# Moving the adjacency count check off the block-building path, and splitting the layer-0 epilogue between VectorE and ScalarE

A Trainium2 kernel in raw Bass, reviewed for correctness before it was run.

## The reference

~~~python
import numpy as np
import jax
import jax.numpy as jnp
def _softmax(x, axis=-1):
    return jax.nn.softmax(x, axis=axis)
def _gelu(x):
    return jax.nn.gelu(x, approximate=True)
def _silu(x):
    return jax.nn.silu(x)
def _sigmoid(x):
    return jax.nn.sigmoid(x)
def _layernorm(x, axis=-1, eps=1e-05):
    m = jnp.mean(x, axis=axis, keepdims=True)
    v = jnp.var(x, axis=axis, keepdims=True)
    return (x - m) / jnp.sqrt(v + eps)
def _scatter_add(tgt, idx, src, axis=0):
    return tgt.at[idx].add(src)
def _segment_sum(src, seg, n):
    return jax.ops.segment_sum(src, seg, n)
kernel_name = 'mk_gnn_resnorm_d2_gnn_r32_9b8321'
def setup_inputs(seed: int=0):
    np.random.seed(seed)
    _w = jnp.asarray
    def _rec_inputs():
        import jax
        import jax.numpy as jnp
        _gk = jax.random.key(seed)
        x = -0.0003713 + 1 * jax.random.normal(jax.random.fold_in(_gk, 1), (3125, 128), jnp.float32)
        _s = jax.random.randint(jax.random.fold_in(_gk, 2), (50000,), 0, 3125, jnp.int32)
        _d = jax.random.randint(jax.random.fold_in(_gk, 3), (50000,), 0, 3125, jnp.int32)
        _loop = jnp.arange(3125, dtype=jnp.int32)
        src = jnp.concatenate([_s, _d, _loop])
        dst = jnp.concatenate([_d, _s, _loop])
        _o = jnp.argsort(dst, stable=True)
        src = src[_o]
        dst = dst[_o]
        edge_type_8 = jax.random.randint(jax.random.fold_in(_gk, 13), (103125,), 0, 8, jnp.int32)
        edge_weight = jax.random.uniform(jax.random.fold_in(_gk, 14), (103125,), jnp.float32, 0.0, 1)
        return (x, src, dst, edge_type_8, edge_weight)
    x, src, dst, edge_type_8, edge_weight = _rec_inputs()
    def _L0_gnn_setup():
        import jax, jax.numpy as jnp
        import numpy as np
        N = 3125
        E = 50000
        D = 128
        L = 3
        OUT = 128
        key = jax.random.key(seed)
        ks = jax.random.split(key, 6)
        x = jax.random.normal(ks[0], (N, D), dtype=jnp.float32)
        edge_index = jax.random.randint(ks[1], (2, E), 0, N, dtype=jnp.int64)
        s = 1.0 / np.sqrt(D)
        conv_w = jax.random.normal(ks[2], (L, D, D), dtype=jnp.float32) * s
        conv_b = jax.random.normal(ks[3], (L, D), dtype=jnp.float32) * 0.01
        lin_w = jax.random.normal(ks[4], (OUT, D * (L + 1)), dtype=jnp.float32) * (1.0 / np.sqrt(D * (L + 1)))
        lin_b = jax.random.normal(ks[5], (OUT,), dtype=jnp.float32) * 0.01
        return {'x': x, 'edge_index': edge_index, 'conv_w': conv_w, 'conv_b': conv_b, 'lin_w': lin_w, 'lin_b': lin_b}
    _L0_gnn_all = _L0_gnn_setup()
    _L0_gnn_in = {k: v for k, v in _L0_gnn_all.items() if k in ('conv_w', 'conv_b', 'lin_w', 'lin_b')}
    del _L0_gnn_all
    def _L1_gnn_setup():
        import jax, jax.numpy as jnp
        import numpy as np
        N_NODES = 50000
        N_EDGES = 25000
        N_RELS = 8
        N_BASES = 4
        IN_FEAT = 128
        OUT_FEAT = 128
        key = jax.random.key(seed)
        k = jax.random.split(key, 7)
        x = jax.random.normal(k[0], (N_NODES, IN_FEAT), dtype=jnp.float32)
        edge_norm = jax.random.uniform(k[1], (N_EDGES,), dtype=jnp.float32)
        bases = jax.random.normal(k[2], (N_BASES, IN_FEAT, OUT_FEAT), dtype=jnp.float32) * 0.05
        w_comp = jax.random.normal(k[3], (N_RELS, N_BASES), dtype=jnp.float32)
        edge_src = jax.random.randint(k[4], (N_EDGES,), 0, N_NODES, dtype=jnp.int32)
        edge_dst = jax.random.randint(k[5], (N_EDGES,), 0, N_NODES, dtype=jnp.int32)
        edge_type = jax.random.randint(k[6], (N_EDGES,), 0, N_RELS, dtype=jnp.int32)
        return {'x': x, 'edge_norm': edge_norm, 'bases': bases, 'w_comp': w_comp, 'edge_src': edge_src, 'edge_dst': edge_dst, 'edge_type': edge_type}
    _L1_gnn_all = _L1_gnn_setup()
    _L1_gnn_in = {k: v for k, v in _L1_gnn_all.items() if k in ('bases', 'w_comp')}
    del _L1_gnn_all
    return {'x': x, 'src': src, 'dst': dst, 'edge_type_8': edge_type_8, 'edge_weight': edge_weight, 'L0_gnn_conv_w': _L0_gnn_in['conv_w'], 'L0_gnn_conv_b': _L0_gnn_in['conv_b'], 'L0_gnn_lin_w': _L0_gnn_in['lin_w'], 'L0_gnn_lin_b': _L0_gnn_in['lin_b'], 'L1_gnn_bases': _L1_gnn_in['bases'], 'L1_gnn_w_comp': _L1_gnn_in['w_comp']}
def reference(x, src, dst, edge_type_8, edge_weight, L0_gnn_conv_w, L0_gnn_conv_b, L0_gnn_lin_w, L0_gnn_lin_b, L1_gnn_bases, L1_gnn_w_comp):
    import jax
    import jax.numpy as jnp
    def _L0_gnn_ref(x, edge_index, conv_w, conv_b, lin_w, lin_b):
        import jax, jax.numpy as jnp
        import numpy as np
        N = 3125
        E = 50000
        D = 128
        L = 3
        OUT = 128
        n = x.shape[0]
        loop = jnp.arange(n, dtype=edge_index.dtype)
        src = jnp.concatenate([edge_index[0], loop])
        dst = jnp.concatenate([edge_index[1], loop])
        deg = jax.ops.segment_sum(jnp.ones_like(src, dtype=x.dtype), dst, num_segments=n)
        dinv = jnp.where(deg > 0, jax.lax.rsqrt(deg), 0.0)
        norm = (dinv[src] * dinv[dst])[:, None]
        def gcn_conv(h, W, b):
            hw = h @ W.T
            msg = hw[src] * norm
            agg = jax.ops.segment_sum(msg, dst, num_segments=n)
            return agg + b
        h_list = [x]
        for l in range(conv_w.shape[0]):
            h = jax.nn.elu(gcn_conv(h_list[l], conv_w[l], conv_b[l]))
            h = h + h_list[l]
            h_list.append(h)
        node_repr = jnp.concatenate(h_list, axis=1)
        return node_repr @ lin_w.T + lin_b
    def _L1_gnn_ref(x, edge_norm, bases, w_comp, edge_src, edge_dst, edge_type):
        import jax, jax.numpy as jnp
        import numpy as np
        N_NODES = 50000
        N_EDGES = 25000
        N_RELS = 8
        N_BASES = 4
        IN_FEAT = 128
        OUT_FEAT = 128
        N = x.shape[0]
        R = w_comp.shape[0]
        W = jnp.einsum('rb,bio->rio', w_comp, bases)
        msg = x[edge_src] * edge_norm[:, None]
        seg = edge_type * N + edge_dst
        agg = jax.ops.segment_sum(msg, seg, num_segments=R * N)
        agg = agg.reshape(R, N, -1)
        out = jnp.einsum('rni,rio->no', agg, W)
        return out
    edge_index = jnp.stack([src, dst])
    x = _layernorm(x + _L0_gnn_ref(x, edge_index, L0_gnn_conv_w, L0_gnn_conv_b, L0_gnn_lin_w, L0_gnn_lin_b), axis=-1)
    x = _layernorm(x + _L1_gnn_ref(x, edge_weight, L1_gnn_bases, L1_gnn_w_comp, src, dst, edge_type_8), axis=-1)
    return x
_drawn_inputs = setup_inputs
def setup_inputs(seed=0):
    import zlib
    import numpy as np
    out = dict(_drawn_inputs(seed))
    spreads = {}
    factors = {'L0_gnn_conv_b': 3.571, 'L0_gnn_lin_b': 3.657}
    for name, (base, spread) in spreads.items():
        noise = np.random.default_rng([zlib.crc32(name.encode()), seed]).standard_normal(out[name].shape)
        drawn = base * np.exp(spread * noise) if base else spread * noise
        out[name] = jnp.asarray(drawn.astype(out[name].dtype))
    for name, factor in factors.items():
        out[name] = (out[name] * factor).astype(out[name].dtype)
    return out
~~~

## The kernel before

This version passed the check below.

Parts that the change does not touch are left out, as marked.

~~~python
import concourse.bass as bass
from concourse import mybir
from contextlib import ExitStack
def build_program(nc, x, src, dst, etype, eweight, conv_w, conv_b, lin_w, lin_b, bases, w_comp, out):
    fp32, bf16 = mybir.dt.float32, mybir.dt.bfloat16
    i32, u32 = mybir.dt.int32, mybir.dt.uint32
    ALU = mybir.AluOpType
    ACT = mybir.ActivationFunctionType
    AX = mybir.AxisListType
    ds = bass.ds
    P = 128
    N, D = x.shape
    E = src.shape[0]
    LAYERS = conv_w.shape[0]
    RELS, NB = w_comp.shape
    BLK = 125
    NBLK = N // BLK
    ROWL = E // BLK
    TILES = -(-E // P)
    TPB = 33
    BT = 3
    TB = TPB // BT
    AHEAD = 4
    GB = [0, 12, 24, TPB]
    DN = 80
    DH = 15
    SN = N - DN * DH
    NCHK = -(-SN // P)
    LNODES = SN - P * (NCHK - 1)
    LTILES = -(-(LNODES * TPB) // P) + 6
    TS = TPB * (NCHK - 1) + LTILES
    PG = -(-DH * DN // (2 * P))
    PAIRS = P * PG
    DC = TS + TS % 2
    EC = DC + PAIRS
    QD = DN // 8
    STEP = [2 * QD * j // TPB for j in range(TPB + 1)]
    CODES = 2 * NBLK
    assert NCHK == DH + 1 and DN == 8 * QD and PAIRS == (DH + 1) * DN // 2
    PADN = 4095
    assert N == NBLK * BLK and E == ROWL * BLK and 0 < LNODES <= P
    BW = 5
    QW = BW * NBLK
    WIN = 256
    WUSE = WIN - 1
    UB = 5
    NBUK = UB * P
    SSTEP = 165
    NSMP = E // SSTEP // BLK
    GRP = 4
    GN = GRP * BW
    NGRP = -(-(N // BW) // GRP)
    CH = 480
    GPC = CH // GN
    NCH = -(-N // CH)
    LASTG = NGRP - GPC * (NCH - 1)
    CW = [CH] * (NCH - 1) + [N - CH * (NCH - 1)]
    SW = [CH] * (NCH - 1) + [LASTG * GN]
    COFF = [CH * NBLK * c for c in range(NCH)]
    ADJ = COFF[-1] + NBLK * SW[-1]
    UBT = 4
    NUB = -(-NBLK // UBT)
    LAG = 4
    WN = 48
    WBACK = 21
    LO = [P * j // TPB - WBACK for j in range(TPB)]
    AT = WBACK
    ABOVE = P - WBACK
    SPLIT = (P * BT) * 7 // TPB - WBACK
    HB = 7
    SPILL = LO[TPB - 1] + WN - P
    MAGIC = 12582912.0
    EPS = 1e-5
    BIG = 6 * P
    TAILR = TILES - BIG
    LEFT = E - (TILES - 1) * P
    ctx = ExitStack()
    with ctx:
        def sb(name, shape, dt):
            return ctx.enter_context(nc.sbuf_tensor(name, shape, dt))
        def sem(name):
            return ctx.enter_context(nc.semaphore(name))
        ps = ctx.enter_context(nc.psum_tensor("ps", [P, 8, 512], fp32))
# ... lines 84 to 103 left out
        adj = arena[:, ADJ // 2:ADJ].bitcast(mybir.dt.float8e5)
        def carve(byte, cols, dt, size):
            return arena[:, byte // 2:(byte + cols * size) // 2].bitcast(dt)
        dstP = carve(0, ROWL, i32, 4)
# ... lines 108 to 112 left out
        EW = UB * WIN
# ... lines 114 to 122 left out
        RAW = 7 * P
# ... lines 124 to 134 left out
        SLOTS = 4
        uflat = arena[:, 50304 // 2:(50304 + 7168 + 16384) // 2]
        sT = [uflat[:, 1280 * a:1280 * (a + 1)] for a in range(2)]
        identb = arena[:, 47616 // 2:47616 // 2 + P]
        totals = carve(47872, 4, fp32, 4)
        flagf = carve(47904, 4, fp32, 4)
        degc = sb("degc", [P, UB, BW], fp32)
        nstart = sb("nstart", [P, UB, BW], fp32)
        wposf = sb("wposf", [P, PG], fp32)
        wpos = sb("wpos", [P, PG], u32)
        excess = sb("excess", [P, 1], fp32)
        minus7 = sb("minus7", [P, 1], fp32)
        OHC = 2 * P * GRP * 2
        hot = [[uflat[:, 3584 + OHC * (2 * s + a):3584 + OHC * (2 * s + a + 1)].rearrange("p (j v t) -> p j v t", v=P, t=2)
                for a in range(2)] for s in range(SLOTS // 2)]
        iota_v = uflat[:, 2560:2560 + 2 * P].rearrange("p (v t) -> p v t", t=2)
        over = uflat[:, 2560 + 2 * P:2560 + 2 * P + 2 * NGRP].bitcast(fp32)
        above = [arena[:, 74000 // 2 + 500 * s:74000 // 2 + 500 * (s + 1)] for s in range(SLOTS)]
        h_old = [carve(at, N, fp32, 4) for at in (0, 60544, 48000)]
        srcI = carve(12544, TS, u32, 4)
        dl = carve(14560, TS, fp32, 4)
        nloD = carve(16576, PAIRS, fp32, 4)
        coefS = carve(19136, NB * DC, fp32, 4).rearrange("p (b t) -> p b t", b=NB)
        tyE = carve(27200, EC, fp32, 4)
        wE = carve(31776, EC, fp32, 4)
        linbB = carve(36352, D, fp32, 4)
        nodeD = carve(36864, PAIRS, fp32, 4)
        dstD = carve(39424, PAIRS, fp32, 4)
        RAWD = (48000, 50560, 41984, 44544)
        rawD = [carve(RAWD[a], PAIRS, dt, 4).rearrange("p (g e) -> p g e", g=PG) for a, dt in enumerate((i32, i32, i32, fp32))]
        rawDf = [carve(RAWD[a], PAIRS, fp32, 4).rearrange("p (g e) -> p g e", g=PG) for a in range(4)]
        insD = carve(78592, PAIRS, fp32, 4)
        srcHi = carve(81152, PAIRS, fp32, 4)
        sD = [carve(at, DN * NB * NBLK, fp32, 4).rearrange("p (m n) -> p m n", n=DN) for at in (27200, 59200)]
        coefD = carve(91200, NB * PAIRS, fp32, 4).rearrange("p (b t) -> p b t", b=NB)
        hiD = carve(101440, PAIRS, fp32, 4)
# ... lines 171 to 192 left out
        MS = 4
# ... lines 194 to 215 left out
        table_d = nc.dram_tensor("table_scratch", [N, D], fp32, kind="Internal").ap()
        dinv_d = nc.dram_tensor("dinv_scratch", [NBUK * BW], fp32, kind="Internal").ap()
        start_d = nc.dram_tensor("start_scratch", [NBUK * BW], fp32, kind="Internal").ap()
        edge_d = [nc.dram_tensor(f"edge_scratch{a}", [P, TILES], dt, kind="Internal").ap()
                  for a, dt in enumerate((fp32, u32, fp32, fp32, fp32))]
        h_d = [nc.dram_tensor(f"h_scratch{l}", [P, N], fp32, kind="Internal").ap() for l in range(LAYERS)]
        x1_d = nc.dram_tensor("x1_scratch", [N, D], fp32, kind="Internal").ap()
# ... lines 223 to 248 left out
        s_tot = sem("totals_ready")
        s_totp = sem("totals_summed")
        s_hot = sem("onehots_ready")
        s_blk = sem("bucket_blocks_ready")
        s_adj = sem("adjacency_written")
        s_w = sem("hw_ready")
        s_uf = sem("u_scaled")
        s_hi = sem("u_part0")
        s_r1 = sem("u_rest1")
        s_mid = sem("u_part1")
        s_u = sem("u_ready")
        s_agg = sem("aggregated")
        s_rd = sem("aggregate_read")
        s_exp = sem("exp_ready")
        s_h = sem("h_ready")
        s_hs = sem("h_stored")
        s_back = [sem(f"reloaded{r}") for r in range(6)]
        s_xb = sem("x_plus_bias")
        s_lin = sem("lin_ready")
        s_var = sem("variance_ready")
        s_std = sem("std_ready")
        s_shift = sem("shift_ready")
        s_x1 = sem("x1_ready")
        s_x1d = sem("x1_stored")
        s_x1r = sem("x1_rows_loaded")
        s_iw = sem("places_in_psum")
        s_st = sem("node_starts_ready")
        s_std_d = sem("node_starts_stored")
        s_stl = sem("window_starts_loaded")
        s_wpos = sem("window_starts_known")
        s_wraw = sem("node_windows_loaded")
# ... lines 280 to 339 left out
        NJ = 2 + 8 + NCH + 6
# ... lines 341 to 345 left out
        def three(a):
            bank = 1 if a < 2 else 5
            return ps[:, bank:bank + 3, 2 * P * (a % 2):2 * P * (a % 2) + 2 * P]
        def agg_bank(l, c):
            return c % 3 if l == 0 else c % 5
        block = ctx.enter_context(nc.Block())
        GC = UBT * BLK
        GW = [min(N, GC * (c + 1)) - GC * c for c in range(NUB)]
        PASSES = 1 + LAYERS + NB
        def general_sp(sp):
            sp.wait_ge(s_x1d, 16 * NUB)
            sp.wait_ge(s_zero, 4)
            sp.dma_start(hT[:, :], h_d[0]).then_inc(e_ld, 16)
            for t, a in ((g_dst, 4), (g_src, 1), (g_w, 3), (g_ty, 2)):
                sp.dma_start(t[:, :], edge_d[a]).then_inc(e_ld, 16)
# ... lines 361 to 389 left out
        def general_act(act):
# ... lines 391 to 394 left out
            for l in range(LAYERS):
                for c in range(NUB):
                    act.wait_ge(e_min, NUB * l + c + 1)
                    nc.scalar.activation(work[:, 1, 0:GW[c]], work[:, 1, 0:GW[c]], ACT.Exp).then_inc(e_exp, 1)
            for r in range(2):
                act.wait_ge(e_var, r + 1)
                nc.scalar.activation(g_std[0:BLK, 0:NBLK], g_mv[0:BLK, :, 1], ACT.Sqrt, bias=epst[0:BLK, 0:1]).then_inc(e_std, 1)
        def general_dve(dve, link):
            V = nc.vector
            dve.wait_ge(e_ld, 16 * 8)
            dve.wait_ge(e_io, 3)
            for r in range(RELS):
                link(V.scalar_tensor_tensor(g_relw[:, :], g_ty[:, :], float(r), g_w[:, :], ALU.is_equal, ALU.mult))
                for b in range(NB):
# ... lines 409 to 411 left out
                    else:
                        link(V.scalar_tensor_tensor(g_coef[:, :, b], g_relw[:, :], k, g_coef[:, :, b], ALU.mult, ALU.add))
            def onehots(p):
                with dve.Fori(0, TILES) as t:
                    dve.wait_ge(e_mm, t + ((TILES + 1) * p + 1))
# ... lines 417 to 425 left out
            dve.wait_ge(e_sq, NUB)
            V.reciprocal(dinv_all[:, :], dinv_all[:, :]).then_inc(e_dinv, 1)
            dve.wait_ge(e_dinv, 1)
            for l in range(LAYERS):
                link(V.tensor_copy(g_h[l][:, :], hT[:, :]))
                V.tensor_tensor(g_hs[:, :], hT[:, :], dinv_all[:, :], ALU.mult).then_inc(e_hs, 1)
                for j in range(NUB):
                    b0, nb = blocks_of(j)[0], len(blocks_of(j))
# ... lines 434 to 438 left out
                for c in range(NUB):
# ... lines 440 to 442 left out
                    link(V.tensor_tensor(z, ps[:, c, 0:w], dinv_all[:, at:at + w], ALU.mult))
                    V.tensor_scalar(m, z, bias, 0.0, ALU.add, ALU.min).then_inc(e_min, 1)
                    link(V.tensor_scalar(z, z, bias, 0.0, ALU.add, ALU.max))
                    link(V.tensor_tensor(h, h, z, ALU.add))
# ... lines 447 to 481 left out
        def general_pe(pe):
            T = nc.tensor
# ... lines 484 to 538 left out
        def _(sp):
# ... lines 540 to 542 left out
            with nc.allow_non_contiguous_dma(reason="three short columns"):
                sp.dma_start(convb[:, :], conv_b.rearrange("l d -> d l")).then_inc(s_wl, 16)
            sp.dma_start(compB[:, :], w_comp.rearrange("(o r) b -> o (r b)", o=1).broadcast_to([P, RELS * NB])).then_inc(s_wl, 16)
            sp.dma_start(xst[0:BLK], x.rearrange("(s p) d -> p s d", p=BLK)).then_inc(s_x, 16)
# ... lines 547 to 560 left out
            with nc.allow_non_contiguous_dma(reason="a column per row block"):
                sp.dma_start(dinv_col[0:BLK, :], dinv_d[0:N].rearrange("(s p) -> p s", p=BLK)).then_inc(s_dinvl, 16)
            sp.dma_start(dinv_all[:, :], dinv_d[0:N].rearrange("(o n) -> o n", o=1).broadcast_to([P, N])).then_inc(s_dinva, 16)
            sp.wait_ge(s_std_d, 16)
            G1 = PG - 1
# ... lines 566 to 573 left out
            sp.wait_ge(s_tot, 2)
            sp.dma_start(h_d[0], hT[:, :]).then_inc(s_hs, 16)
            sp.dma_start(h_old[0], hT[:, :]).then_inc(s_hs, 16)
            A0 = NCH * (LAYERS - 1)
            sp.wait_ge(s_edst, 80)
# ... lines 579 to 583 left out
            for l in range(1, LAYERS):
                sp.wait_ge(s_h, NCH * l)
                if l == LAYERS - 1:
                    sp.wait_ge(s_wjob, 2)
                sp.dma_start(h_old[l], hT[:, :]).then_inc(s_hs, 16)
            sp.wait_ge(s_agg, A0 + 4)
            sp.dma_start(xb[0:BLK], x.rearrange("(s p) d -> p s d", p=BLK)).then_inc(s_back[4], 16)
            sp.dma_start(basesS[:, :, :], bases.rearrange("b i o -> i b o")).then_inc(s_back[4], 16)
# ... lines 592 to 595 left out
            FULL = P * (NCHK - 1)
# ... lines 597 to 621 left out
        def _(pool):
# ... lines 623 to 631 left out
            nc.gpsimd.memset(epst[:, :], EPS).then_inc(s_const, 1)
            nc.gpsimd.memset(minus7[:, :], -7.0).then_inc(s_const, 1)
            nc.gpsimd.memset(dwin[:, :, WUSE:WIN], 0).then_inc(s_const, 1)
            nc.gpsimd.memset(ewin[:, :, WUSE:WIN], 0).then_inc(s_const, 1)
# ... lines 636 to 660 left out
            pool.wait_ge(s_wpos, 1)
            pool.wait_ge(s_agg, NCH + 1)
            flat = [a.rearrange("(n o) -> n o", o=1) for a in (dst, src, etype, eweight)]
            for a in range(4):
# ... lines 665 to 668 left out
            for a in range(3):
                nc.gpsimd.tensor_copy(rawDf[a][:, :, :], rawD[a][:, :, :]).then_inc(s_wflt, 1)
            pool.wait_ge(s_agg, NCH * (LAYERS - 1) + 5)
            nc.gpsimd.iota(iota_w[:, :], pattern=[[1, CODES]], base=0, channel_multiplier=0, allow_small_or_imprecise_dtypes=True).then_inc(s_zero, 1)
            nc.gpsimd.memset(carry[:, :, :], 0.0).then_inc(s_zero, 1)
            pool.wait_ge(s_agg, NCH * (LAYERS - 1) + 6)
            nc.gpsimd.iota(iota_l[:, :], pattern=[[1, BLK]], base=0, channel_multiplier=0, allow_small_or_imprecise_dtypes=True).then_inc(s_zero, 1)
            nc.gpsimd.memset(zeros[:, :], 0.0).then_inc(s_zero, 1)
# ... lines 677 to 691 left out
        def _(act):
            n = 0
            def take(dest, rows, cols):
                nonlocal n
                act.wait_ge(s_job, n + 1)
                nc.scalar.copy(dest, ps[0:rows, n % 7, 0:cols]).then_inc(s_ev, 1)
                n += 1
            take(wT[:, :, :].rearrange("p l d -> p (l d)"), P, LAYERS * D)
# ... lines 700 to 703 left out
            for a in range(3):
                act.wait_ge(s_raw[a], 48)
                nc.scalar.copy(rawf[a][:, 0:6, :], raws[a][:, 0:6, :]).then_inc(s_rawf, 1)
                nc.scalar.copy(rawf[a][0:TAILR, 6, :], raws[a][0:TAILR, 6, :]).then_inc(s_rawf, 1)
            for a in range(4):
                take(edgeT[a][:, 0:512], P, 512)
                take(edgeT[a][:, 512:TILES], P, TILES - 512)
            for q in range(3):
                for a in range(2):
# ... lines 713 to 715 left out
                    for bb in range(nb):
                        ins = nc.scalar.copy(o[:, bb, :, :], ps[:, n % 7, 256 * bb:256 * bb + 256].rearrange("p (h g) -> p h g", h=2))
                        if bb == nb - 1:
                            ins.then_inc(s_ev, 1)
                        else:
                            ins.then_inc(s_ach, 1)
                    n += 1
            act.wait_ge(s_deg, 1)
            nc.scalar.activation(deg[:, :, :], deg[:, :, :], ACT.Sqrt, bias=onesf[:, 0:1]).then_inc(s_sq, 1)
            act.wait_ge(s_const, 6)
            act.wait_ge(s_ev, NJ)
            act.wait_ge(s_dl, 1)
            def write_block(c, i, slot):
                region = adj[:, COFF[c]:COFF[c] + NBLK * SW[c]].rearrange("p (s n) -> p s n", s=NBLK)
                k = GPC * c + 2 * i + slot
                act.wait_ge(s_blk, k + 1)
                at = i * (2 * GN) + slot * GN
                nc.scalar.copy(region[:, :, at:at + GN], ps[:, 3 + k % SLOTS, 0:GN * NBLK].rearrange("p (n s) -> p s n", s=NBLK), saturate=False).then_inc(s_ach, 1)
                counts = ps[:, 3 + k % SLOTS, 0:GN * NBLK]
                nc.scalar.activation(above[k % SLOTS], counts, ACT.Relu, bias=minus7[:, 0:1], accum_out=over[:, k:k + 1]).then_inc(s_adj, 1)
            def parts(l, t):
                if t < NUB:
                    b0, nb = blocks_of(t)[0], len(blocks_of(t))
                    act.wait_ge(s_uf, NUB * l + t + 1)
                    nc.scalar.copy(u[0:BLK, b0:b0 + nb, 0, :], work[0:BLK, t % 3, 0:nb * D].rearrange("p (s d) -> p s d", d=D)).then_inc(s_hi, 1)
                if 0 < t <= NUB:
                    b0, nb = blocks_of(t - 1)[0], len(blocks_of(t - 1))
                    act.wait_ge(s_r1, NUB * l + t)
                    nc.scalar.copy(u[0:BLK, b0:b0 + nb, 1, :], work[0:BLK, (t - 1) % 3, 0:nb * D].rearrange("p (s d) -> p s d", d=D)).then_inc(s_mid, 1)
            def exps(l, c):
                act.wait_ge(s_rd, 2 * NCH * l + 2 * c + 2)
                nc.scalar.activation(work[:, 1, 0:CW[c]], work[:, 1, 0:CW[c]], ACT.Exp).then_inc(s_exp, 1)
            for i in range(GPC // 2):
                for slot in range(2):
                    write_block(0, i, slot)
                if i >= LAG:
                    parts(0, i - LAG)
            act.wait_ge(s_edst, 80)
            for c in range(1, NCH):
                for slot in range(2):
                    write_block(c, 0, slot)
                if c >= 2:
                    exps(0, c - 2)
                for i in range(1, (GPC if c < NCH - 1 else LASTG) // 2):
                    for slot in range(2):
                        write_block(c, i, slot)
            write_block(NCH - 1, LASTG // 2, 0)
            for c in (NCH - 2, NCH - 1):
                exps(0, c)
            for l in range(1, LAYERS):
                for t in range(NUB + 1):
                    parts(l, t)
                if l == LAYERS - 1:
                    for a, o in enumerate((dstD, nloD, tyE[:, DC:EC], wE[:, DC:EC])):
                        act.wait_ge(s_wjob, a // 2 * 2 + 2)
                        nc.scalar.copy(o[:, 0:4 * P].rearrange("p (k n) -> p k n", k=2), three(a)[:, 0:2, :]).then_inc(s_ach, 1)
                        nc.scalar.copy(o[:, 4 * P:PAIRS], three(a)[:, 2, 0:P]).then_inc(s_wev, 1)
                for c in range(NCH):
                    exps(l, c)
            for j in range(NUB + 1):
                if j < NUB:
                    b0, nb = blocks_of(j)[0], len(blocks_of(j))
                    act.wait_ge(s_var, j + 1)
                    nc.scalar.activation(rstd[0:BLK, b0:b0 + nb], mv[0:BLK, b0:b0 + nb, 1], ACT.Sqrt, bias=epst[0:BLK, 0:1]).then_inc(s_std, 1)
                if j > 0:
                    b0, nb = blocks_of(j - 1)[0], len(blocks_of(j - 1))
                    act.wait_ge(s_shift, j)
                    for q in range(b0, b0 + nb):
                        ins = nc.scalar.activation(xb[0:BLK, q, :], xb[0:BLK, q, :], ACT.Identity, bias=shift[0:BLK, q:q + 1], scale=rstd[0:BLK, q:q + 1])
                        ins.then_inc(s_x1, 1) if q == b0 + nb - 1 else ins.then_inc(s_ach, 1)
            act.wait_ge(s_flag, 1)
            covered = act.value_load(flag[0:1, 0:1], min_val=0, max_val=1)
            with act.If(covered == 1):
                act.wait_ge(s_zero, 4)
                nc.scalar.copy(ps[:, 4, 0:CODES], iota_w[:, :]).then_inc(s_iw, 1)
                def onehots(c, k):
                    for i in range(4):
                        ins = nc.scalar.activation(hotD[:, k % 2, i, :], iota_l[:, :], ACT.Abs, bias=nloD[:, ds(c * (4 * QD) + (4 * k + i), 1)])
                        if i == 3:
                            ins.then_inc(s_abs, 1)
                        else:
                            ins.then_inc(s_ach, 1)
                    act.wait_ge(s_abs, c * QD + (k + 1))
                    hq = hotD[:, k % 2, :, :].rearrange("p i v -> p (i v)")
                    nc.scalar.activation(hq, hq, ACT.Relu, bias=onesf[:, 0:1], scale=-1.0).then_inc(s_ho, 1)
                def evict(c, k, half):
                    for w in range(2):
                        act.wait_ge(s_sb, c * (2 * QD) + (2 * k + w + 1))
                        at = 8 * k + 4 * w
                        o = sD[half][0:BLK, :, at:at + 4].rearrange("p m (n t) -> p m n t", t=2)
                        nc.scalar.copy(o, ps[0:BLK, 6 + w, 0:2 * NB * CODES].rearrange("p (n m t) -> p m n t", n=2, t=2)).then_inc(s_se, 1)
                def root(c):
                    act.wait_ge(s_fv, c + 1)
                    nc.scalar.activation(fst[:, 8:9], fst[:, 7:8], ACT.Sqrt, bias=epst[:, 0:1]).then_inc(s_fs, 1)
                def root_dense(h):
                    act.wait_ge(s_dv, h + 1)
                    nc.scalar.activation(fstD[0:DN, 8:9], fstD[0:DN, 7:8], ACT.Sqrt, bias=epst[0:DN, 0:1]).then_inc(s_dsq, 1)
                def copy_dense(h):
                    act.wait_ge(s_dp, h + 1)
                    nc.scalar.copy(aggD[:, :, :].rearrange("p b n -> p (b n)"), ps[:, 5, 0:NB * DN]).then_inc(s_da, 1)
                def chunk(c, rank, half, following=True):
                    for k in range(QD):
                        if k == 0 and rank >= 2:
# ... lines 819 to 845 left out
        def _(dve):
            chain = [0]
            def link(ins):
                chain[0] = chain[0] + 1
                ins.then_inc(s_vch, 1)
                dve.wait_ge(s_vch, chain[0])
            def rolled(lo, hi, links, body):
                start = chain[0]
                with dve.Fori(lo, hi) as i:
# ... lines 855 to 857 left out
            V = nc.vector
# ... lines 859 to 894 left out
            V.scalar_tensor_tensor(baseT[:, 0:TS], dlT[:, 0:TS], float(WN), inT[:, 0:TS], ALU.is_lt, ALU.mult,
                                   accum_out=totals[:, 1:2]).then_inc(s_dl, 1)
            dve.wait_ge(s_ev, NJ)
            for k in range(BW + 1):
                V.tensor_scalar(less[:, k, :], sT[1][:, :], float(NBLK * k), None, ALU.is_lt).then_inc(s_below, 1)
            def degrees():
# ... lines 901 to 903 left out
                link(V.memset(totals[:, 2:4], 0.0))
                V.tensor_reduce(totals[:, 0:1], deg[:, :, :], AX.XY, ALU.add).then_inc(s_tot, 1)
                dve.wait_ge(s_tot, 1)
                link(V.tensor_copy(degc[:, :, :], deg[:, :, :]))
# ... lines 908 to 921 left out
            BANK0 = [0, 1, 2, 7, 0, 1, 2]
            def onehots(k, pair, first, groups=2):
                if not first:
                    dve.wait_ge(s_blk, k - (SLOTS - 2))
                for a in range(2):
                    w = (P, QW)[a]
# ... lines 928 to 939 left out
            def parts(l):
                for t in range(NUB + 2):
                    if t < NUB:
                        scaled(l, t)
                    if 1 <= t <= NUB:
                        q = t - 1
                        b0, nb = blocks_of(q)[0], len(blocks_of(q))
                        dve.wait_ge(s_hi, NUB * l + q + 1)
                        wk = work[0:BLK, q % 3, 0:nb * D].rearrange("p (s d) -> p s d", d=D)
                        V.tensor_tensor(wk, wk, u[0:BLK, b0:b0 + nb, 0, :], ALU.subtract).then_inc(s_r1, 1)
                    if t >= 2:
                        q = t - 2
                        b0, nb = blocks_of(q)[0], len(blocks_of(q))
                        dve.wait_ge(s_mid, NUB * l + q + 1)
                        wk = work[0:BLK, q % 3, 0:nb * D].rearrange("p (s d) -> p s d", d=D)
                        V.tensor_tensor(u[0:BLK, b0:b0 + nb, 2, :], wk, u[0:BLK, b0:b0 + nb, 1, :], ALU.subtract).then_inc(s_u, 1)
                dve.wait_ge(s_u, NUB * l + NUB)
            def post(l, c):
                w, at = CW[c], CH * c
                z, m = work[:, 0, 0:w], work[:, 1, 0:w]
                h = hT[:, at:at + w]
                b = convb[:, ds(l, 1)]
                dve.wait_ge(s_agg, NCH * l + c + 1)
                V.tensor_tensor(z, ps[:, agg_bank(l, c), 0:w], dinv_all[:, at:at + w], ALU.mult).then_inc(s_rd, 1)
                dve.wait_ge(s_rd, 2 * NCH * l + 2 * c + 1)
                V.tensor_scalar(m, z, b, 0.0, ALU.add, ALU.min).then_inc(s_rd, 1)
                dve.wait_ge(s_rd, 2 * NCH * l + 2 * c + 2)
                link(V.tensor_scalar(z, z, b, 0.0, ALU.add, ALU.max))
                link(V.tensor_tensor(h, h, z, ALU.add))
                dve.wait_ge(s_exp, NCH * l + c + 1)
                V.scalar_tensor_tensor(h, m, -1.0, h, ALU.add, ALU.add).then_inc(s_h, 1)
                dve.wait_ge(s_h, NCH * l + c + 1)
            def relation(r, dense):
                lo, n, coef = (DC, PAIRS, coefD) if dense else (0, DC, coefS)
# ... lines 974 to 988 left out
            def windows():
# ... lines 990 to 998 left out
                link(V.scalar_tensor_tensor(nloD[:, :], srcHi[:, :], float(BLK), nloD[:, :], ALU.mult, ALU.subtract))
                link(V.tensor_tensor(totals[:, 1:2], totals[:, 1:2], totals[:, 3:4], ALU.add))
            for i in range(GPC // 2):
                onehots(2 * i, i % 2, i < 2)
                if i == 0:
                    degrees()
                if i == 1:
                    roots()
                    starts()
                if i == LAG:
                    dve.wait_ge(s_dinvl, 16)
                if LAG <= i < NUB + LAG:
                    scaled(0, i - LAG)
            dve.wait_ge(s_u, NUB)
            for c in range(1, NCH):
                for pair in range(2):
                    onehots(GPC * c + 2 * pair, pair, False)
                if c == 2:
                    dve.wait_ge(s_hs, 32)
                    dve.wait_ge(s_dinva, 16)
                if c >= 2:
                    post(0, c - 2)
                if c == 4:
                    dve.wait_ge(s_stl, 112)
                    link(V.tensor_scalar(wposf[:, :], wposf[:, :], 0.0, float(E - P), ALU.max, ALU.min))
                    V.tensor_copy(wpos[:, :], wposf[:, :]).then_inc(s_wpos, 1)
                with dve.Fori(1, (GPC if c < NCH - 1 else LASTG) // SLOTS) as i:
                    for pair in range(2):
                        onehots(i * SLOTS + (GPC * c + 2 * pair), pair, False)
            onehots(NGRP - 1, 0, False, groups=1)
            for c in (NCH - 2, NCH - 1):
                post(0, c)
            parts(1)
            dve.wait_ge(s_adj, NGRP)
            link(V.tensor_reduce(excess[:, :], over[:, :], AX.X, ALU.max))
            dve.wait_ge(s_hs, 48)
            dve.wait_ge(s_back[1], 48)
            for c in range(NCH):
                post(1, c)
                if 1 <= c <= RELS // 2:
                    relation(2 * c - 2, False)
                    relation(2 * c - 1, False)
            L = LAYERS - 1
            parts(L)
            dve.wait_ge(s_hs, 16 * LAYERS + 16)
            for c in range(NCH):
                post(L, c)
                if c == 0:
                    windows()
                    V.tensor_scalar(totals[:, 2:3], excess[:, :], 0.0, float(E) / P, ALU.is_equal, ALU.mult).then_inc(s_tot, 1)
                if c == 3:
                    dve.wait_ge(s_totp, 1)
                    link(V.tensor_scalar(flagf[0:1, 0:3], ps[0:1, 7, 0:3], float(E), None, ALU.is_equal))
                    link(V.tensor_tensor(flagf[0:1, 0:1], flagf[0:1, 0:1], flagf[0:1, 1:2], ALU.mult))
                    link(V.tensor_tensor(flagf[0:1, 0:1], flagf[0:1, 0:1], flagf[0:1, 2:3], ALU.mult))
                    V.tensor_copy(flag[0:1, 0:1], flagf[0:1, 0:1]).then_inc(s_flag, 1)
                if c == 2:
                    link(V.scalar_tensor_tensor(hiD[:, :], srcHi[:, :], 2.0, dstD[:, :], ALU.mult, ALU.add))
                if 1 <= c <= RELS // 2:
                    relation(2 * c - 2, True)
                    relation(2 * c - 1, True)
                if c == RELS // 2 + 1:
                    dve.wait_ge(s_back[4], 32)
                    link(V.tensor_tensor(xb[0:BLK], xb[0:BLK], linbB[0:BLK, None, :].broadcast_to([BLK, NBLK, D]), ALU.add))
            for t in range(NUB + 1):
                if t < NUB:
# ... lines 1065 to 1206 left out
        def _(pe):
            T = nc.tensor
# ... lines 1209 to 1237 left out
            for q in range(3):
                pe.wait_ge(s_win, 2 * min(2 * q + 2, UB))
                for v in (swf, hif):
                    job([(256 * bb + P * h, 256 * bb + P * (h + 1), v[:, 2 * q + bb, P * h:P * (h + 1)], P)
# ... lines 1242 to 1250 left out
            def build(k, slot, first, c=None, q0=0, count=0):
                pe.wait_ge(s_hot, k // 2 * 2 + 2)
                if not first:
                    pe.wait_ge(s_adj, k - (SLOTS - 1))
                done = 0
                for at in range(2 * GRP):
# ... lines 1257 to 1261 left out
                    while done < count * (at + 1) // (2 * GRP):
                        one_row(0, c, q0 + done // 3, done % 3, first=(q0 == 0))
                        done += 1
            def one_row(l, c, s, k, first=False, end=False):
                region = adj[0:BLK, COFF[c]:COFF[c] + NBLK * SW[c]].rearrange("p (s n) -> p s n", s=NBLK)
                return T.matmul(ps[:, agg_bank(l, c), 0:CW[c]], u[0:BLK, s, k, :], region[:, s, 0:CW[c]],
                                start=(first and s == 0 and k == 0), stop=(end and k == 2))
            def rows(l, c, s, first=False, end=False):
                for k in range(3):
                    last = one_row(l, c, s, k, first, end)
# ... lines 1272 to 1300 left out
            for c in range(1, NCH):
# ... lines 1302 to 1305 left out
                if c == 1:
                    pe.wait_ge(s_u, NUB)
                pe.wait_ge(s_adj, GPC * c)
                if c - 1 >= 3:
                    pe.wait_ge(s_rd, 2 * (c - 1 - 3) + 1)
                for q in range(per):
                    rows(0, c - 1, q, first=(q == 0))
# ... lines 1313 to 1317 left out
                own_loops(0, c - 1)
                rows(0, c - 1, NBLK - 1, end=True).then_inc(s_agg, 1)
            pe.wait_ge(s_adj, NGRP)
            pe.wait_ge(s_rd, 2 * (NCH - 1 - 3) + 1)
            for s in range(NBLK - 1):
                rows(0, NCH - 1, s, first=(s == 0))
            own_loops(0, NCH - 1)
            rows(0, NCH - 1, NBLK - 1, end=True).then_inc(s_agg, 1)
            def node_windows(turn):
                for a in (2 * turn, 2 * turn + 1):
# ... lines 1328 to 1330 left out
            for l in range(1, LAYERS):
                if l > 1:
                    pe.wait_ge(s_rel, l - 1)
                for j in range(NUB):
                    pe.wait_ge(s_h, l * NCH + (cover(j) - NCH))
                    if j >= 3:
                        pe.wait_ge(s_uf, NUB * l + j - 2)
                    products(l, j)
                if l == LAYERS - 1:
                    pe.wait_ge(s_wflt, 3)
                    node_windows(0)
                for c in range(NCH):
                    if l == LAYERS - 1 and c == 1:
                        node_windows(1)
                        pe.wait_ge(s_wev, 2)
                    if c >= 5:
                        pe.wait_ge(s_rd, 2 * NCH * l + 2 * (c - 5) + 1)
                    if l == LAYERS - 1 and c == 3:
                        pe.wait_ge(s_wev, 4)
                        pe.wait_ge(s_tot, 3)
                        pe.wait_ge(s_dl, 1)
                        T.matmul(ps[0:1, 7, 0:3], onesf[:, 0:1], totals[:, 0:3], start=True, stop=True).then_inc(s_totp, 1)
                    for s in range(NBLK - 1):
                        if c == 0 and s % UBT == 0:
                            pe.wait_ge(s_u, NUB * l + s // UBT + 1)
                        rows(l, c, s, first=(s == 0))
                    if c == 0:
                        pe.wait_ge(s_u, NUB * l + NUB)
                    own_loops(l, c)
                    rows(l, c, NBLK - 1, end=True).then_inc(s_agg, 1)
            pe.wait_ge(s_flag, 1)
            pe.wait_ge(s_rel, LAYERS - 1)
            pe.wait_ge(s_hs, 16 * LAYERS + 16)
            pe.wait_ge(s_back[0], 32)
            pe.wait_ge(s_back[4], 32)
            for j in range(NUB):
                pe.wait_ge(s_h, NCH * (LAYERS - 1) + cover(j))
                if j >= 3:
                    pe.wait_ge(s_var, j - 2)
# ... lines 1370 to 1377 left out
            with pe.If(covered == 1):
                pe.wait_ge(s_zero, 4)
                pe.wait_ge(s_x1, NUB)
                def tile(c, j, count):
                    q = j // BT
                    if j % BT == 0:
                        pe.wait_ge(s_g[q], c * (16 * BT) + 16 * min(BT, count - j))
                        pe.wait_ge(s_m, c * TB + (q + 1))
                    if j < (HB * BT if count == TPB else 2 * BT):
# ... lines 1387 to 1394 left out
                def half_quad(c, d, head):
# ... lines 1396 to 1405 left out
                    last.then_inc(s_sb, 1)
                def dense(s, half):
                    last = T.matmul(ps[:, 5, 0:NB * DN].rearrange("p (b n) -> p b n", b=NB), xb[0:BLK, s, :],
                                    sD[half][0:BLK].rearrange("p (b v) n -> p b v n", b=NB)[:, :, s, :], start=(s == 0), stop=(s == NBLK - 1))
# ... lines 1410 to 1418 left out
                def finish_dense(h):
# ... lines 1420 to 1423 left out
                    last.then_inc(s_df, 1)
                def chunk(c, rank, half, count=TPB):
                    full = count == TPB
                    if full:
# ... lines 1428 to 1464 left out
_INS = ['x', 'src', 'dst', 'edge_type_8', 'edge_weight', 'L0_gnn_conv_w', 'L0_gnn_conv_b', 'L0_gnn_lin_w',
        'L0_gnn_lin_b', 'L1_gnn_bases', 'L1_gnn_w_comp']
_OUTS = [((3125, 128), 'float32')]
def kernel(**inputs):
# ... lines 1469 to 1474 left out
    for name in _INS:
        a = _np.ascontiguousarray(inputs[name])
        arrays[f"in_{name}_dram"] = a
        args.append(nc.dram_tensor(f"in_{name}_dram", a.shape, _mybir.dt.from_np(a.dtype), kind="ExternalInput").ap())
    for i, (shape, dtype) in enumerate(_OUTS):
        dt = _mybir.dt.from_np(_np.dtype(dtype))
        args.append(nc.dram_tensor(f"out_{i}_dram", shape, dt, kind="ExternalOutput").ap())
# ... lines 1482 to 1486 left out
~~~

## The change

The change shortens ScalarE's work per adjacency block: `write_block` now only copies counts from PSUM into the fp8 adjacency. The "no count above 7" test becomes 40 range scans of the stored adjacency, done in the slack of layers 1 and 2. In layer 0 the epilogue of the first five chunks is split into `post_first` and `post_second`, with a one-hot pair between them. ScalarE takes over the positive part as a Relu with bias. The flag's reduction moves into layer 2, and its matmul and evaluation move one chunk later, to make room.

~~~diff
--- before.py
+++ after.py
@@ -147,10 +147,12 @@
         OHC = 2 * P * GRP * 2
         hot = [[uflat[:, 3584 + OHC * (2 * s + a):3584 + OHC * (2 * s + a + 1)].rearrange("p (j v t) -> p j v t", v=P, t=2)
                 for a in range(2)] for s in range(SLOTS // 2)]
         iota_v = uflat[:, 2560:2560 + 2 * P].rearrange("p (v t) -> p v t", t=2)
-        over = uflat[:, 2560 + 2 * P:2560 + 2 * P + 2 * NGRP].bitcast(fp32)
-        above = [arena[:, 74000 // 2 + 500 * s:74000 // 2 + 500 * (s + 1)] for s in range(SLOTS)]
+        RANGE = [(at, min(at + 2000, ADJ)) for at in range(0, ADJ, 2000)]
+        EARLY = 28
+        over = carve(78016, len(RANGE), fp32, 4)
+        above = [carve(74000 + 2000 * s, 2000, mybir.dt.float8e5, 1) for s in range(2)]
         h_old = [carve(at, N, fp32, 4) for at in (0, 60544, 48000)]
         srcI = carve(12544, TS, u32, 4)
         dl = carve(14560, TS, fp32, 4)
         nloD = carve(16576, PAIRS, fp32, 4)
@@ -260,8 +262,10 @@
         s_agg = sem("aggregated")
         s_rd = sem("aggregate_read")
         s_exp = sem("exp_ready")
         s_h = sem("h_ready")
+        s_rng = sem("range_checked")
+        s_pos = sem("positive_part_ready")
         s_hs = sem("h_stored")
         s_back = [sem(f"reloaded{r}") for r in range(6)]
         s_xb = sem("x_plus_bias")
         s_lin = sem("lin_ready")
@@ -729,11 +733,13 @@
                 region = adj[:, COFF[c]:COFF[c] + NBLK * SW[c]].rearrange("p (s n) -> p s n", s=NBLK)
                 k = GPC * c + 2 * i + slot
                 act.wait_ge(s_blk, k + 1)
                 at = i * (2 * GN) + slot * GN
-                nc.scalar.copy(region[:, :, at:at + GN], ps[:, 3 + k % SLOTS, 0:GN * NBLK].rearrange("p (n s) -> p s n", s=NBLK), saturate=False).then_inc(s_ach, 1)
-                counts = ps[:, 3 + k % SLOTS, 0:GN * NBLK]
-                nc.scalar.activation(above[k % SLOTS], counts, ACT.Relu, bias=minus7[:, 0:1], accum_out=over[:, k:k + 1]).then_inc(s_adj, 1)
+                nc.scalar.copy(region[:, :, at:at + GN], ps[:, 3 + k % SLOTS, 0:GN * NBLK].rearrange("p (n s) -> p s n", s=NBLK), saturate=False).then_inc(s_adj, 1)
+            def check_range(lo, hi):
+                for k in range(lo, hi):
+                    a0, a1 = RANGE[k]
+                    nc.scalar.activation(above[k % 2][:, 0:a1 - a0], adj[:, a0:a1], ACT.Relu, bias=minus7[:, 0:1], accum_out=over[:, k:k + 1], saturate=False).then_inc(s_rng, 1)
             def parts(l, t):
                 if t < NUB:
                     b0, nb = blocks_of(t)[0], len(blocks_of(t))
                     act.wait_ge(s_uf, NUB * l + t + 1)
@@ -755,8 +761,10 @@
                 for slot in range(2):
                     write_block(c, 0, slot)
                 if c >= 2:
                     exps(0, c - 2)
+                    z = work[:, 0, 0:CW[c - 2]]
+                    nc.scalar.activation(z, z, ACT.Relu, bias=convb[:, 0:1]).then_inc(s_pos, 1)
                 for i in range(1, (GPC if c < NCH - 1 else LASTG) // 2):
                     for slot in range(2):
                         write_block(c, i, slot)
             write_block(NCH - 1, LASTG // 2, 0)
@@ -771,8 +779,13 @@
                         nc.scalar.copy(o[:, 0:4 * P].rearrange("p (k n) -> p k n", k=2), three(a)[:, 0:2, :]).then_inc(s_ach, 1)
                         nc.scalar.copy(o[:, 4 * P:PAIRS], three(a)[:, 2, 0:P]).then_inc(s_wev, 1)
                 for c in range(NCH):
                     exps(l, c)
+                    if l < LAYERS - 1:
+                        check_range(EARLY * c // NCH, EARLY * (c + 1) // NCH)
+                    elif c < 2:
+                        half = (len(RANGE) - EARLY) // 2
+                        check_range(EARLY + half * c, EARLY + half if c == 0 else len(RANGE))
             for j in range(NUB + 1):
                 if j < NUB:
                     b0, nb = blocks_of(j)[0], len(blocks_of(j))
                     act.wait_ge(s_var, j + 1)
@@ -953,8 +966,24 @@
                         dve.wait_ge(s_mid, NUB * l + q + 1)
                         wk = work[0:BLK, q % 3, 0:nb * D].rearrange("p (s d) -> p s d", d=D)
                         V.tensor_tensor(u[0:BLK, b0:b0 + nb, 2, :], wk, u[0:BLK, b0:b0 + nb, 1, :], ALU.subtract).then_inc(s_u, 1)
                 dve.wait_ge(s_u, NUB * l + NUB)
+            def post_first(c):
+                w, at = CW[c], CH * c
+                z, m = work[:, 0, 0:w], work[:, 1, 0:w]
+                dve.wait_ge(s_agg, c + 1)
+                V.tensor_tensor(z, ps[:, agg_bank(0, c), 0:w], dinv_all[:, at:at + w], ALU.mult).then_inc(s_rd, 1)
+                dve.wait_ge(s_rd, 2 * c + 1)
+                V.tensor_scalar(m, z, convb[:, 0:1], 0.0, ALU.add, ALU.min).then_inc(s_rd, 1)
+            def post_second(c):
+                w, at = CW[c], CH * c
+                z, m = work[:, 0, 0:w], work[:, 1, 0:w]
+                h = hT[:, at:at + w]
+                dve.wait_ge(s_pos, c + 1)
+                link(V.tensor_tensor(h, h, z, ALU.add))
+                dve.wait_ge(s_exp, c + 1)
+                V.scalar_tensor_tensor(h, m, -1.0, h, ALU.add, ALU.add).then_inc(s_h, 1)
+                dve.wait_ge(s_h, c + 1)
             def post(l, c):
                 w, at = CW[c], CH * c
                 z, m = work[:, 0, 0:w], work[:, 1, 0:w]
                 h = hT[:, at:at + w]
@@ -1010,15 +1039,17 @@
                 if LAG <= i < NUB + LAG:
                     scaled(0, i - LAG)
             dve.wait_ge(s_u, NUB)
             for c in range(1, NCH):
-                for pair in range(2):
-                    onehots(GPC * c + 2 * pair, pair, False)
+                onehots(GPC * c, 0, False)
                 if c == 2:
                     dve.wait_ge(s_hs, 32)
                     dve.wait_ge(s_dinva, 16)
                 if c >= 2:
-                    post(0, c - 2)
+                    post_first(c - 2)
+                onehots(GPC * c + 2, 1, False)
+                if c >= 2:
+                    post_second(c - 2)
                 if c == 4:
                     dve.wait_ge(s_stl, 112)
                     link(V.tensor_scalar(wposf[:, :], wposf[:, :], 0.0, float(E - P), ALU.max, ALU.min))
                     V.tensor_copy(wpos[:, :], wposf[:, :]).then_inc(s_wpos, 1)
@@ -1028,10 +1059,8 @@
             onehots(NGRP - 1, 0, False, groups=1)
             for c in (NCH - 2, NCH - 1):
                 post(0, c)
             parts(1)
-            dve.wait_ge(s_adj, NGRP)
-            link(V.tensor_reduce(excess[:, :], over[:, :], AX.X, ALU.max))
             dve.wait_ge(s_hs, 48)
             dve.wait_ge(s_back[1], 48)
             for c in range(NCH):
                 post(1, c)
@@ -1044,10 +1073,13 @@
             for c in range(NCH):
                 post(L, c)
                 if c == 0:
                     windows()
+                if c == 2:
+                    dve.wait_ge(s_rng, len(RANGE))
+                    link(V.tensor_reduce(excess[:, :], over[:, :], AX.X, ALU.max))
                     V.tensor_scalar(totals[:, 2:3], excess[:, :], 0.0, float(E) / P, ALU.is_equal, ALU.mult).then_inc(s_tot, 1)
-                if c == 3:
+                if c == 4:
                     dve.wait_ge(s_totp, 1)
                     link(V.tensor_scalar(flagf[0:1, 0:3], ps[0:1, 7, 0:3], float(E), None, ALU.is_equal))
                     link(V.tensor_tensor(flagf[0:1, 0:1], flagf[0:1, 0:1], flagf[0:1, 1:2], ALU.mult))
                     link(V.tensor_tensor(flagf[0:1, 0:1], flagf[0:1, 0:1], flagf[0:1, 2:3], ALU.mult))
@@ -1344,9 +1376,9 @@
                         node_windows(1)
                         pe.wait_ge(s_wev, 2)
                     if c >= 5:
                         pe.wait_ge(s_rd, 2 * NCH * l + 2 * (c - 5) + 1)
-                    if l == LAYERS - 1 and c == 3:
+                    if l == LAYERS - 1 and c == 4:
                         pe.wait_ge(s_wev, 4)
                         pe.wait_ge(s_tot, 3)
                         pe.wait_ge(s_dl, 1)
                         T.matmul(ps[0:1, 7, 0:3], onesf[:, 0:1], totals[:, 0:3], start=True, stop=True).then_inc(s_totp, 1)
~~~

## The check

The check is the build for the chip, then a run in the instruction-level simulator with its race detector on. The run must end, and the outputs must be finite and agree with the reference within bounds. The ways it can end:

A. it passes
B. a data race: two accesses to the same memory (SBUF, PSUM or DRAM) that nothing orders, a PSUM bank conflict among them
C. a semaphore race: a wait that different increments can meet, or an increment or clear that is not ordered with a wait and can change what the wait sees
D. deadlock or hang: instructions wait on each other for ever, whether the build finds the cycle, the simulator stops, or the run times out
E. NaN or inf turns up in an output or on the way
F. wrong values: finite, but they differ from the reference by more than the check allows
G. a read of memory that was never written or still holds another tile's data, or an access out of bounds
H. the build refuses the kernel: no space, an operand or instruction that the hardware rules do not allow, or a check of the builder such as low-precision accumulation
I. the chip stops the program with an error

## The review, before the run

**Scratch `above` (least trust).** `check_range` issues back-to-back ScalarE activations into `above[k % 2]`, with no wait between k and k+2.
- Previously `above[k % SLOTS]` was ordered by semaphores. Block k+4 waits on `s_blk`, and PE's build behind that waits `s_adj >= k + 1`.
- Now only ScalarE program order separates two writes to one slot. Nobody reads the slot.
- The kernel already relies on in-order completion per engine: the old copy incremented only `s_ach`, while PE waited on the later `s_adj`. `general_dve` also overwrites `z` right after an unsynchronised read of it.
- Same-engine read-after-write is always guarded in this kernel. Write-after-write of a dead output is weaker, but no line closes it.

**Adjacency read by ScalarE.**
- RANGE has 40 entries over 78500 columns, the last 500 wide.
- Every column is written: 6 chunks × 24 groups × 20, plus 13 × 20 = 260, each times 25 blocks, on all 128 partitions.
- ScalarE's own earlier writes are ordered through `s_adj` (PE), `s_agg`, `s_rd`, then the wait in `exps(0, 6)`.

**Adjacency overwritten in layer 2.**
- It starts at arena byte 78500. Scans 0..27 (columns below 56000) run in layer 1, before the `s_hi`/`s_mid` and `s_exp` steps that gate layer-2 overwrites.
- Scans 28..39 read bytes 134500..157000. A write there needs chunk 4 finished, so `s_agg` at A0+5 or more.
- PE waits `s_tot >= 3` before chunk 4, and that increment follows VectorE's `s_rng` wait for 40.
- `xb` and `basesS`, released at A0+4, can only use chunks 0–3, columns below 48000, which are already scanned.

**`over`.** Bytes 78016..78176 lie after `above` (ends 78000) and before adj. The only visible overlap is `sD[1]`, written after the flag. Some carves are hidden. All 40 columns are written before the reduce.

**Counts.**
- `s_rng`: 7 × 4 + 6 + 6 = 40.
- `s_pos`: 5 increments; the waits are 1..5.
- `s_rd`: five `post_first` calls give 10, then `post(0, 5)` waits 11.
- `s_adj`: still one per block, now on the copy, which is the only PSUM reader left.
- No visible wait uses `s_ach`.

**Layer-0 split.**
- ScalarE's Relu on `z` follows `s_rd >= 2c + 2`, so VectorE has finished both writing `z` and reading it for `m`.
- VectorE resumes at `s_pos`; the next write of `z` follows a `link`.
- `convb` reaches ScalarE transitively, since VectorE used it before that `s_rd` increment.
- The `s_hs` and `s_dinva` waits still precede the first use.

**Deadlock.**
- ScalarE's `write_block(c, 0, 0/1)` needs only the first one-hot pair, issued before `post_first`.
- The second pair waits for `s_blk >= GPC * c`, which needs nothing from the current epilogue.
- `post_second` then waits for ScalarE, which is free.
- In layer 2, all 12 scans follow `exps` 0 and 1. VectorE waits at chunk 2, PE at chunk 4, and VectorE's flag step at chunk 4. No cycle.

**PSUM.** Bank 7 is free once `s_wev` reaches 4, waited on just before the totals matmul. Aggregation uses banks 0..4 in layers 1 and 2, so dropping that wait before chunk 3 is harmless.

**Numerics.**
- e5m2 holds 0..8 exactly. Rounding 9 to 8 still exceeds 7, so the test is equivalent.
- Relu(z + b) equals the old max. E/P = 805.6640625 is exact, so the flag sum still equals E.

**Build.** `saturate=False` is now also on `activation`, and an fp8 output is paired with an fp32 accumulator. Both look acceptable, though no earlier line uses that combination. Two more semaphores are allocated.

Chances: A 52, B 32, C 2, D 3, E 1, F 3, G 2, H 4, I 1.
Forecast: A

## The result

The version failed with a data race.

~~~text
RaceCondition: Single-core race (core 0)
WRITE(arena) without proper synchronization with prior op WRITE(arena) which is Activation instruction #233, but this WRITE is only synchronized with Activation instructions through #231.
Prior Instruction I-2675 : ACT Activation out=[dt.float8e5@arena_set+74000:[[157000, 128], [1, 2000]], dt.float32@arena_set+19504:[[39250, 128], [1, 1]]] in=[dt.float8e5@arena_set+78500:[[157000, 128], [1, 2000]], dt.float32@minus7_set:[[1, 128], [1, 1]], 1, 0] func=ActivationFunctionType.Relu  update:S[range_checked]++1
Current Instruction I-2677 : ACT Activation out=[dt.float8e5@arena_set+74000:[[157000, 128], [1, 2000]], dt.float32@arena_set+19506:[[39250, 128], [1, 1]]] in=[dt.float8e5@arena_set+82500:[[157000, 128], [1, 2000]], dt.float32@minus7_set:[[1, 128], [1, 1]], 1, 0] func=ActivationFunctionType.Relu  update:S[range_checked]++1
~~~

## The repair

A later version passed the same check. Against the failing version:

~~~diff
--- before.py
+++ after.py
@@ -732,18 +732,20 @@
             def write_block(c, i, slot):
                 region = adj[:, COFF[c]:COFF[c] + NBLK * SW[c]].rearrange("p (s n) -> p s n", s=NBLK)
                 k = GPC * c + 2 * i + slot
                 act.wait_ge(s_blk, k + 1)
                 at = i * (2 * GN) + slot * GN
                 nc.scalar.copy(region[:, :, at:at + GN], ps[:, 3 + k % SLOTS, 0:GN * NBLK].rearrange("p (n s) -> p s n", s=NBLK), saturate=False).then_inc(s_adj, 1)
             def check_range(lo, hi):
                 for k in range(lo, hi):
                     a0, a1 = RANGE[k]
+                    if k >= 2:
+                        act.wait_ge(s_rng, k - 1)
                     nc.scalar.activation(above[k % 2][:, 0:a1 - a0], adj[:, a0:a1], ACT.Relu, bias=minus7[:, 0:1], accum_out=over[:, k:k + 1], saturate=False).then_inc(s_rng, 1)
             def parts(l, t):
                 if t < NUB:
                     b0, nb = blocks_of(t)[0], len(blocks_of(t))
                     act.wait_ge(s_uf, NUB * l + t + 1)
                     nc.scalar.copy(u[0:BLK, b0:b0 + nb, 0, :], work[0:BLK, t % 3, 0:nb * D].rearrange("p (s d) -> p s d", d=D)).then_inc(s_hi, 1)
                 if 0 < t <= NUB:
                     b0, nb = blocks_of(t - 1)[0], len(blocks_of(t - 1))
                     act.wait_ge(s_r1, NUB * l + t)
~~~

## Why

The fault is in `check_range`. It writes a throwaway result into `above[k % 2]` and has no wait inside its loop:

`nc.scalar.activation(above[k % 2][:, 0:a1 - a0], adj[:, a0:a1], ACT.Relu, ...).then_inc(s_rng, 1)`

There are two slots, at arena bytes 74000 and 76000, so scan k rewrites the bytes that scan k − 2 wrote.

With N = 3125 and CH = 480, NCH is 7. In layer 1, trip c = 0 calls `check_range(EARLY * c // NCH, EARLY * (c + 1) // NCH)`, which is `check_range(0, 4)`. ScalarE therefore issues scans 0, 1, 2 and 3 one after another.

The message names two of them. The prior instruction reads the arena at +78500, the start of the adjacency, and accumulates at fp32 index 19504. Since 19504 × 4 = 78016, that column is `over[:, 0]`, so this is scan 0.

The current instruction reads at +82500, which is 4000 bytes further, and accumulates at 19506. That is `over[:, 2]`, so this is scan 2. Both write 2000 bytes at +74000.

The tool says that the second write is synchronized only through Activation instruction #231, while scan 0 is #233. For these two writes ScalarE's issue order did not count; a wait was needed. The last wait before the scans is the one in `exps(1, 0)` on `s_rd`. VectorE raises that after it has waited on `s_mid` for the last copy of `parts(1, NUB)`. It fits that this copy is #231, the Exp #232 and scan 0 #233, though these numbers are inferred, not printed per line.

Before the change the same kind of scratch was ordered through PE. `above[k % SLOTS]` had four slots. Block k waits `act.wait_ge(s_blk, k + 1)`, and PE's `build` of block k first waits `pe.wait_ge(s_adj, k - (SLOTS - 1))`. The value k − 3 means that block k − 4, the previous user of the slot, had finished its Relu, because that Relu raised `s_adj`. Moving the test into a loop of its own removed this chain and put nothing in its place.

The reuse is unordered across trips as well. In trip c = 1, scan 4 rewrites the slot of scan 2. The `s_rd` wait in `exps(1, 1)` depends on VectorE having seen `exps(1, 0)`, which was issued before scans 0 to 3. The run stopped at the first report, so this pair is reasoning from the code.

The repair adds two lines:

`if k >= 2:` / `act.wait_ge(s_rng, k - 1)`

Only the scans raise `s_rng`, one each, so the value k − 1 means that scans 0 to k − 2 have completed. Scan 2 waits for 1, which covers scan 0. Since k runs over all 40 ranges, the wait also covers reuse across trips. It cannot deadlock, because the increments it needs come earlier in the same stream.

This orders the writes; it does not hide them from the checker. Yet what it protects is scratch that no printed line reads.

These two lines are the whole repair, so the layer-0 split, `s_pos`, `over`, the moved reduction and the moved flag steps needed no change to pass. The evidence does not show what the failing version would have computed had the run continued.

## On a chip

Probably no harm: no printed line reads `above`, each scan accumulates into its own column of `over`, and VectorE waits for all 40 scans before the reduction, so whichever write lands last leaves only dead bytes. The Trainium skill's PSUM page also describes ScalarE's queue as strict FIFO. This rests on the code and that page; no chip run is shown.

## The review in hindsight

The review found the right place and stated the cause. Its first item says "Now only ScalarE program order separates two writes to one slot", and it even showed how the old version was ordered through `s_blk` and `s_adj`. It gave B 32 and still forecast A.

The step that went wrong is taking "The kernel already relies on in-order completion per engine" as support here. The statement fits the `s_ach` example, but neither example is like this case. With `s_ach` and `s_adj`, PE does wait on a semaphore raised by a later ScalarE instruction, so a wait exists; in `check_range` there is none. The overwrite of `z` in `general_dve` is a write after a read, not a write after a write.

"Nobody reads the slot" holds for the printed lines, but it bears on harm and not on whether two writes are ordered. The item then ends "no line closes it", which left the suspicion open.

Counting one trip shows that the case arises: `check_range(0, 4)` runs four scans over two slots with no wait between them. What stayed undecided was whether ScalarE's issue order alone would count, and the run shows that it does not. The printed lines pointed that way: VectorE uses `link` to wait between dependent steps of its own, and the old `above` had a semaphore path back to its previous writer.

The other items agree with the repaired version, which passed without touching them.

## What to carry to other kernels

When work moves off a path that was paced by another engine, list the orderings which that pacing gave for free, and rebuild each one for every buffer that moved. A scratch output that nobody reads still counts: here the race detector demanded a wait between two writes to the same bytes although both came from ScalarE. For a rotating buffer of S slots, look for a wait before use k which proves that use k − S has completed.
